# A change to a kernel

A Trainium2 kernel in raw Bass. Each change is traced through the code before it is run; then its result is given, and at the end why.

## The inputs

From the reference program:

~~~python
kernel_name = 'mk_cond_seq_d2_seqx_r2_0f648b'
~~~

The reference program's inputs, by name, type and shape:

~~~text
x: float32 [8, 512, 512]
fside_BxS_0: float32 [8, 512]
cond_1024: float32 [8, 512]
L0_cond_Wq: float32 [512, 512]
L0_cond_bq: float32 [512]
L0_cond_Wk: float32 [512, 512]
L0_cond_bk: float32 [512]
L0_cond_Wv: float32 [512, 512]
L0_cond_bv: float32 [512]
L0_cond_W1: float32 [512, 2048]
L0_cond_b1: float32 [2048]
L0_cond_W2: float32 [2048, 512]
L0_cond_b2: float32 [512]
L0_cond_Wc: float32 [1024, 3072]
L0_cond_bc: float32 [3072]
L0_cond_ln1_g: float32 [512]
L0_cond_ln1_b: float32 [512]
L0_cond_ln2_g: float32 [512]
L0_cond_ln2_b: float32 [512]
L1_cond_norm1_g: float32 [512]
L1_cond_norm1_b: float32 [512]
L1_cond_Wq: float32 [512, 512]
L1_cond_Wk: float32 [512, 512]
L1_cond_Wv: float32 [512, 512]
L1_cond_Wo: float32 [512, 512]
L1_cond_norm2_g: float32 [512]
L1_cond_norm2_b: float32 [512]
L1_cond_W1: float32 [512, 2048]
L1_cond_W2: float32 [2048, 512]
L1_cond_ada_W: float32 [512, 3072]
L1_cond_ada_b: float32 [3072]
~~~

## The kernel

This version passes the check below. Parts that the changes do not touch are left out, as marked.

~~~python
from contextlib import ExitStack
import concourse.bass as bass
import numpy as np
from concourse import mybir
F32 = mybir.dt.float32
F32R = mybir.dt.float32r
ACT = mybir.ActivationFunctionType
ALU = mybir.AluOpType
AX = mybir.AxisListType
B, S, D = 8, 512, 512
P = 128
KC = D // P
TT = S // P
FF = 4 * D
FC = FF // P
H = 16
HD = D // H
HG = P // HD
EPS = 1e-5
SCALE0 = float(D) ** -0.5
SCALE1 = float(HD) ** -0.5
PA, PB, PC, PD = range(4)
TURN_TRANSPOSES = [KC, KC, KC + 3 * H, KC]
W_UNITS = [6, FC, 8, FC]
W_FIRST = [0, 6, 6 + FC, 14 + FC]
def seq(phase, n):
# ... lines 27 to 32 stand in the diff
T_ORDER = [(0, 0), (0, 1), (0, 2), (1, 0), (1, 1)]
for _h in range(H):
    T_ORDER += [x for x in ((_h + 2, 0), (_h + 2, 1), (_h + 1, 2)) if x[0] < H]
T_USE = {x: i for i, x in enumerate(T_ORDER)}
def build(nc, a):
    ctx = ExitStack()
    with ctx:
        def sb(name, shape, dt=F32):
            return ctx.enter_context(nc.sbuf_tensor(name, shape, dt))
        def sem(name):
            return ctx.enter_context(nc.semaphore(name))
        R = sb("pe_operands", [P, 40960], F32R)
# ... lines 45 to 48 left out
        XH, XL = r(32768, KC, S), r(34816, KC, S)
        A_W = [[r(W_SLOT * (2 * w + part), KC, D) for part in range(2)] for w in range(3)]
        A_QH, A_QL, A_KH, A_KL, A_VH, A_VL, A_PH, A_PL = [r(12288 + 2048 * i, 4, 512) for i in range(8)]
# ... lines 52 to 55 left out
        HH = [r(36864 + 1024 * i, 512) for i in range(4)]
        HL = [r(36864 + 1024 * i + 512, 512) for i in range(4)]
        C_W = [[r(W_SLOT * (2 * w + part), KC, D) for part in range(2)] for w in range(4)]
        VS = r(16384, TT, H * 96)
        VSH = VS.rearrange("p t (h c) -> p t h c", c=96)
# ... lines 61 to 64 left out
        PTH = [r(at, TT, S) for at in (27136, 36864)]
        PTL = [r(at, TT, S) for at in (29184, 38912)]
        OTH, OTL = XH, XL
        MM = sb("minus_max_split", [P, 3, TT, 2], F32R)
        ID_R = sb("identity_r", [P, P], F32R)
        F = sb("work", [P, 12288])
        def f(at, *shape):
            ap = F[:, at:at + int(np.prod(shape))]
            return ap if len(shape) == 1 else ap.rearrange("p (a b) -> p a b", b=shape[-1])
        XLN, Y, XRES = f(0, TT, D), f(2048, KC, S), f(4096, TT, D)
        TMP = [f(6144, 512), f(6656, 512)]
        GATE = f(7168, 512)
        A_P = f(7680, TT, S)
        A_VT = [f(9728, 512), f(10240, 512)]
        BV = f(10752, 512)
# ... lines 80 to 90 stand in the diff
        COND_ROWS = F[0:B, 0:1024]
        VEC_ROWS = F[0:104, 1024:1152]
        ID_F = sb("identity", [P, P])
        MINUS_HALF = sb("minus_half", [P, TT])
        COS, SIN = sb("cos", [P, TT, HD]), sb("sin", [P, TT, HD])
        CT = sb("cond_T", [P, 8, B])
        ST_ = sb("silu_T", [P, 4, B])
        SE = sb("silu_exp", [P, 4, B])
        VEC = sb("vectors_T", [P, 104])
        MOD = sb("mod_T", [P, 4, 4, B])
        LN_SCALE = sb("ln_scale", [P, 4, KC, B])
        LN_SHIFT = sb("ln_shift", [P, 4, KC, B])
        STATS = sb("bn_stats", [P, TT, 6])
# ... lines 104 to 114 stand in the diff
            return ap[bass.ds(n, 1)].rearrange("o (t p) d -> p (o t) d", p=P)
        const_ld, vec_done, const_evac, consts = sem("const_loaded"), sem("const_transposed"), sem("const_evacuated"), sem("pool_consts")
        idr_rdy, silu_a = sem("identity_r_ready"), sem("silu_steps")
        modw_ld, modw_done = [sem("mod_weights_0"), sem("mod_weights_1")], sem("mod_products")
        mod_steps, gates_st = sem("mod_steps"), sem("gates_stored")
        gate_evac = sem("gate_evacuated")
        w_ld, w_split = [sem("weights_0"), sem("weights_1")], sem("weights_split")
        xln_ld, ln_v, ln_rstd = sem("ln_input_loaded"), sem("ln_steps"), sem("rstd_ready")
        t_done, t_evac = sem("transposed"), sem("transpose_evacuated")
        y_rdy, xh_rdy, xl_rdy = sem("y_ready"), sem("xh_ready"), sem("xl_ready")
        res_ld, gate_ld, tmp_rdy, res_step, res_done, stored = (
            sem("residual_loaded"), sem("gate_loaded"), sem("branch_ready"), sem("gated"), sem("residual_added"), sem("stored"))
        row_ld = sem("bias_rows_loaded")
        a_qkv, a_qkh, a_evac, a_vhi, a_vlo = sem("a_qkv_done"), sem("a_qk_hi"), sem("a_qkv_evacuated"), sem("a_v_hi"), sem("a_v_lo")
        a_s, a_mx, a_exp, a_pp, a_ppa, a_ppe, a_rs = (sem("a_scores"), sem("a_max"), sem("a_exp"), sem("a_probs_T"),
                                                     sem("a_probs_T_hi"), sem("a_probs_T_lo"), sem("a_row_sum_inv"))
        a_pv = sem("a_attn")
        m_up = {ph: sem(f"up_done_{ph}") for ph in (PB, PD)}
        m_gelu = {ph: sem(f"gelu_{ph}") for ph in (PB, PD)}
        m_hi = {ph: sem(f"hidden_hi_{ph}") for ph in (PB, PD)}
        m_lo = {ph: sem(f"hidden_lo_{ph}") for ph in (PB, PD)}
        m_down = {ph: sem(f"down_done_{ph}") for ph in (PB, PD)}
        b_gelu = sem("b_out_gelu")
# ... lines 138 to 154 stand in the diff
            if not last:
                return phase, n + 1
            return (phase + 1, 0) if phase < PD else None
        def over_sequences(eng, body, phase):
            body(phase, 0, True, False)
            with eng.Fori(1, B - 1) as n:
                body(phase, n, False, False)
            body(phase, B - 1, False, True)
        block = ctx.enter_context(nc.Block())
        @block.sync
        def _(sp):
            sp.dma_start(COND_ROWS[:, 0:512], a["fside"]).then_inc(const_ld, 16)
            sp.dma_start(COND_ROWS[:, 512:1024], a["cond"]).then_inc(const_ld, 16)
            at = 0
            for name in ("bc", "ada_b", "ln1_g", "ln1_b", "ln2_g", "ln2_b", "n1_g", "n1_b", "n2_g", "n2_b", "bq", "bk", "b1"):
                rows = a[name].shape[0] // P
# ... lines 171 to 174 left out
            for g in range(4):
                src = a[("bc", "ada_b")[g // 2]][(0, 3, 2, 5)[g] * D:((0, 3, 2, 5)[g] + 1) * D]
                sp.dma_start(GBIAS[:, g * D:(g + 1) * D], src.partition_broadcast(B)).then_inc(const_ld, 16)
            def load_unit(u):
# ... lines 179 to 182 left out
                if phase in (PA, PC):
                    w = a[(("Wq0", "Wk0", "Wv0"), ("Wq1", "Wk1", "Wv1", "Wo1"))[phase == PC][j // 2]]
                    src = w.rearrange("(k p) n -> p k n", p=P)[:, 2 * (j % 2):2 * (j % 2) + 2, :]
# ... lines 186 to 204 left out
            def load_ln(phase, n):
                if phase > PA:
                    since(sp, stored, 16 * (seq(phase - 1, n) + 1))
                first = isinstance(n, int) and n == 0
# ... lines 209 to 214 left out
                else:
                    sp.wait_ge(t_done, transposes_before(phase, n) - TURN_TRANSPOSES[phase])
                sp.dma_start(XLN, tokens(x_in[phase], n)).then_inc(xln_ld, 16)
            def load_residual(phase, n):
                turn = seq(phase, n)
                since(sp, stored, 16 * turn)
                sp.dma_start(XRES, tokens(x_in[phase], n)).then_inc(res_ld, 16)
                sp.dma_start(GATE, gates_d[phase, bass.ds(n, 1), :].rearrange("o d -> (o d)").partition_broadcast(P)).then_inc(gate_ld, 16)
            sp.wait_ge(modw_done, 12)
            for u in range(2, 6):
                load_unit(u)
            sp.dma_start(XLN, tokens(x_in[PA], 0)).then_inc(xln_ld, 16)
# ... lines 227 to 239 stand in the diff
                if last and phase < PD:
                    for j in range(8 if phase == PB else 2):
                        load_unit(W_FIRST[phase + 1] + j)
                sp.wait_ge(res_done, TT * (seq(phase, n) + 1))
                sp.dma_start(tokens(x_out[phase], n), XRES).then_inc(stored, 16)
                if nxt:
                    load_residual(*nxt)
                if last and phase == PA:
                    sp.dma_start(B2, a["b2"].partition_broadcast(P)).then_inc(row_ld, 16)
            for phase in range(4):
                over_sequences(sp, body, phase)
            sp.wait_ge(stored, 16 * 4 * B)
        @block.gpsimd
        def _(pool):
# ... lines 254 to 261 left out
            def add_residual(phase, n):
                turn = seq(phase, n)
                pool.wait_ge(res_ld, 16 * (turn + 1))
                for t in range(TT):
# ... lines 266 to 270 left out
                    else:
                        pool.wait_ge(tmp_rdy, TT * (turn) + t + 1)
                    pool.tensor_tensor(XRES[:, t], XRES[:, t], TMP[t % 2], ALU.add).then_inc(res_done, 1)
            rstd(0)
            def plain_body(phase, n, first, last):
                nxt = after(phase, n, last)
                if nxt:
                    rstd(seq(*nxt))
                add_residual(phase, n)
            def c_body(phase, n, first, last):
                for u in range(2 * TT):
# ... lines 282 to 308 stand in the diff
        @block.vector
        def _(dve):
            dve.wait_ge(consts, 3)
            dve.tensor_copy(ID_R[:], ID_F[:]).then_inc(idr_rdy, 1)
            dve.wait_ge(vec_done, 1)
            dve.tensor_copy(CT[:], PS[:, 0, 0:64].rearrange("p (k b) -> p k b", b=B)).then_inc(const_evac, 1)
# ... lines 315 to 317 left out
            dve.tensor_scalar(SE[:], SE[:], 1.0, None, ALU.add).then_inc(silu_a, 1)
            dve.wait_ge(silu_a, 2)
            dve.reciprocal(SE[:], SE[:]).then_inc(silu_a, 1)
# ... lines 321 to 345 left out
            for layer in range(2):
                dve.wait_ge(modw_done, 6 * layer + 6)
                for half in range(2):
# ... lines 349 to 351 left out
                    src = PS[:, 1 + layer, 64 * half:64 * half + 64].rearrange("p (v b) -> p v b", b=B)
# ... lines 353 to 445 left out
            def mlp_body(phase, n, first, last):
# ... lines 447 to 471 left out
                for t in range(TT):
                    tmp_free(turn, t)
                    if phase == PB:
                        dve.tensor_tensor(TMP[t % 2], PS[:, t, :], B2, ALU.add).then_inc(tmp_rdy, 1)
                    else:
                        dve.tensor_tensor(TMP[t % 2], PS[:, t, :], GATE, ALU.mult).then_inc(tmp_rdy, 1)
            def c_body(phase, n, first, last):
                turn = seq(phase, n)
                nxt = after(phase, n, last)
                if first:
                    dve.wait_ge(const_ld, 16 * N_CONST)
                    dve.wait_ge(m_down[PB], FC * B)
# ... lines 484 to 495 stand in the diff
                    if u == 0:
                        since(dve, c_oadd, H * n)
                    dve.tensor_tensor(dst, src, COS[:, t].unsqueeze(1).broadcast_to([P, H, HD]), ALU.mult).then_inc(c_rot, 1)
                    dve.tensor_tensor(rot[:, :, 0:HD // 2], src[:, :, 1::2],
                                      SIN[:, t, 0:HD // 2].unsqueeze(1).broadcast_to([P, H, HD // 2]), ALU.mult).then_inc(c_rot, 1)
                    dve.wait_ge(c_rot, 16 * n + 2 * u + 2)
                    dve.tensor_tensor(rot[:, :, HD // 2:HD], src[:, :, 0::2],
                                      SIN[:, t, HD // 2:HD].unsqueeze(1).broadcast_to([P, H, HD // 2]), ALU.mult).then_inc(c_evac, 1)
                def stack(h):
                    i = h % 2
                    dve.wait_ge(t_done, transposes_c(n, h - 2, 1))
                    cols = slice(h * HD, (h + 1) * HD)
                    for x, (src, st, hi2, lo) in enumerate(((QF, QS[i], slice(0, 2), slice(64, 96)), (KF, KS[i], slice(0, 3, 2), slice(32, 64)))):
                        out = st.rearrange("p t (c d) -> p t c d", d=HD)[:, :, hi2, :]
# ... lines 510 to 521 stand in the diff
                    dve.tensor_scalar(MM[:, h % 3, :, 0], MX1[:, h % 3], -1.0, None, ALU.mult).then_inc(c_mm, 1)
                    dve.wait_ge(c_mm, 2 * (H * n + h) + 1)
                    dve.scalar_tensor_tensor(MM[:, h % 3, :, 1], MX1[:, h % 3], -1.0, MM[:, h % 3, :, 0].bitcast(F32),
# ... lines 525 to 572 stand in the diff
                for t in range(TT):
                    dve.wait_ge(c_wo, TT * n + t + 1)
                    tmp_free(turn, t)
                    dve.tensor_tensor(TMP[t % 2], PS[:, t, :], GATE, ALU.mult).then_inc(tmp_rdy, 1)
# ... lines 577 to 579 left out
        def _(act):
            act.wait_ge(const_evac, 1)
            act.activation(SE[:], CT[:, 4:8], ACT.Exp, scale=-1.0).then_inc(silu_a, 1)
            def evacuate_y(phase, n):
                turn = seq(phase, n)
                since(act, xl_rdy, KC * turn)
                for k in range(KC):
                    act.wait_ge(t_done, transposes_before(phase, n) - KC + k + 1)
                    act.activation(Y[:, k], PS[:, 6 + k % 2, :], ACT.Identity,
# ... lines 589 to 597 stand in the diff
            evacuate_y(PA, 0)
            split_x(PA, 0, None)
            def a_body(phase, n, first, last):
                nxt = after(phase, n, last)
                since(act, a_s, TT * n)
                for u in range(2 * KC):
                    hi, vec = ((A_QH, VECQ), (A_KH, VECK))[u // KC]
                    k = u % KC
                    act.wait_ge(a_qkv, 12 * n + u + 1)
                    act.activation(hi[:, k], PS[:, u % 4, :], ACT.Identity, bias=VEC[:, vec + k:vec + k + 1]).then_inc(a_qkh, 1)
                since(act, a_pv, TT * n)
# ... lines 609 to 614 left out
                for s in range(TT):
                    act.wait_ge(a_mx, 8 * n + 2 * s + 2)
                    act.activation(A_P[:, s], PS[:, s, :], ACT.Exp, bias=NB[:, s:s + 1], scale=SCALE0,
                                   accum_out=SM[:, s:s + 1]).then_inc(a_exp, 1)
                for s in range(TT):
                    act.wait_ge(a_pp, TT * n + s + 1)
                    act.activation(A_PH[:, s], PS[:, 4 + s % 2, :], ACT.Identity).then_inc(a_ppa, 1)
                if nxt:
                    split_x(*nxt, (phase, n))
            def mlp_body(phase, n, first, last):
                nxt = after(phase, n, last)
                for j in range(FC):
                    act.wait_ge(m_up[phase], FC * n + j + 1)
# ... lines 628 to 634 stand in the diff
                    since(act, m_down[phase], FC * n + j - 3)
                    act.activation(HH[j % 4], HID[j % 4], ACT.Identity).then_inc(m_hi[phase], 1)
                    if j == 10 and nxt:
                        evacuate_y(*nxt)
                if nxt:
                    split_x(*nxt, (phase, n))
                if phase == PB:
                    for t in range(TT):
                        act.wait_ge(tmp_rdy, TT * seq(phase, n) + t + 1)
                        act.activation(TMP[t % 2], TMP[t % 2], ACT.Gelu).then_inc(b_gelu, 1)
            def c_body(phase, n, first, last):
                nxt = after(phase, n, last)
# ... lines 647 to 655 stand in the diff
                def evacuate_q(h):
                    since(act, c_st, 64 * n + TT * max(h - 2, 0))
                    evacuate(h, 0, 96, QT[h % 3][0:96])
                def evacuate_k(h):
                    evacuate(h, 1, 96, KT[h % 3][0:96])
# ... lines 661 to 710 stand in the diff
        @block.tensor
        def _(pe):
            def product(out, x, w, start, stop):
                (xh, xl), (wh, wl) = x, w
                pe.matmul(out, xh, wh, start=start, stop=False)
                pe.matmul(out, xh, wl, start=False, stop=False)
                return pe.matmul(out, xl, wh, start=False, stop=stop)
            pe.wait_ge(const_ld, 16 * N_CONST)
            pe.wait_ge(consts, 3)
            for k in range(8):
                pe.transpose(PS[:, 0, B * k:B * k + B], COND_ROWS[:, P * k:P * k + P], ID_F[0:B, 0:B])
# ... lines 722 to 724 left out
            for blk in range(12):
# ... lines 726 to 732 left out
                if is_gate:
                    g = 2 * layer + (v > 2)
                    for k in range(kn):
                        mm = pe.matmul(PS[0:B, 3 + g, :], c[:, k, :], w[:, k, :], start=k == 0, stop=k == kn - 1)
                else:
                    at = [x for x in range(6) if x not in ((0, 3), (2, 5))[layer]].index(v)
                    for fc in range(KC):
                        o = PS[:, 1 + layer, 32 * at + B * fc:32 * at + B * fc + B]
                        for k in range(kn):
                            mm = pe.matmul(o, w[:, k, P * fc:P * fc + P], c[:, k, :], start=k == 0, stop=k == kn - 1)
                mm.then_inc(modw_done, 1)
            def transpose_x(phase, n):
                turn = seq(phase, n)
                pe.wait_ge(ln_v, LN_STEPS * (turn + 1))
                for k in range(KC):
                    since(pe, y_rdy, KC * turn + k - 1)
                    for t in range(TT):
                        mm = pe.transpose(PS[:, 6 + k % 2, P * t:P * t + P], XLN[:, t, P * k:P * k + P], ID_F[:])
# ... lines 751 to 753 left out
            def a_body(phase, n, first, last):
# ... lines 755 to 758 left out
                for u in range(2 * KC):
# ... lines 760 to 764 left out
                    wh, wl = A_W[u // KC]
                    for k in range(KC):
                        if u == 0:
                            pe.wait_ge(xl_rdy, KC * turn + k + 1)
                        cols = slice(P * fc, P * fc + P)
                        mm = product(PS[:, u % 4, :], (wh[:, k, cols], wl[:, k, cols]), (XH[:, k], XL[:, k]), k == 0, k == KC - 1)
                    mm.then_inc(a_qkv, 1)
                for t in range(TT):
                    pe.wait_ge(a_evac, 12 * n + 8 + t - 3)
                    wh, wl = A_W[2]
                    for k in range(KC):
                        cols = slice(P * t, P * t + P)
                        mm = product(PS[:, t, :], (XH[:, k, cols], XL[:, k, cols]), (wh[:, k], wl[:, k]), k == 0, k == KC - 1)
                    mm.then_inc(a_qkv, 1)
                for s in range(TT):
                    pe.wait_ge(a_evac, 12 * n + 8 + s + 1)
                    for k in range(KC):
                        cols = slice(P * s, P * s + P)
                        mm = product(PS[:, s, :], (A_QH[:, k, cols], A_QL[:, k, cols]), (A_KH[:, k], A_KL[:, k]), k == 0, k == KC - 1)
# ... lines 784 to 786 left out
                def transpose_p(s):
                    pe.wait_ge(a_exp, TT * n + s + 1)
                    since(pe, a_ppe, TT * n + s - 1)
                    for t in range(TT):
                        mm = pe.transpose(PS[:, 4 + s % 2, P * t:P * t + P], A_P[:, s, P * t:P * t + P], ID_F[:])
                    mm.then_inc(a_pp, 1)
                def attend(s):
                    pe.wait_ge(a_ppe, TT * n + s + 1)
                    if s == 0:
                        pe.wait_ge(a_vlo, TT * n + TT)
                    for t in range(TT):
                        cols = slice(P * t, P * t + P)
                        mm = product(PS[:, s, :], (A_PH[:, s, cols], A_PL[:, s, cols]), (A_VH[:, t], A_VL[:, t]), t == 0, t == TT - 1)
                    mm.then_inc(a_pv, 1)
# ... lines 801 to 806 left out
            def mlp_body(phase, n, first, last):
                turn = seq(phase, n)
                nxt = after(phase, n, last)
                def up(j):
# ... lines 811 to 816 left out
                    for k in range(KC):
                        if j == 0:
                            pe.wait_ge(xl_rdy, KC * turn + k + 1)
                        mm = product(PS[:, 4 + j % 2, :], (wh[:, k], wl[:, k]), (XH[:, k], XL[:, k]), k == 0, k == KC - 1)
                    mm.then_inc(m_up[phase], 1)
                def down(j):
                    pe.wait_ge(m_lo[phase], FC * n + j + 1)
                    _, w = w_chunk(phase, j)
                    for t in range(TT):
                        if j == 0:
                            pe.wait_ge(tmp_rdy, TT * (turn - 1) + t + 1)
                        cols = slice(P * t, P * t + P)
                        mm = product(PS[:, t, :], (HH[j % 4][:, cols], HL[j % 4][:, cols]), w, j == 0, j == FC - 1)
                    mm.then_inc(m_down[phase], 1)
                up(0)
                for j in range(FC):
                    if j + 1 < FC:
# ... lines 834 to 836 left out
                        transpose_x(*nxt)
            def c_body(phase, n, first, last):
                turn = seq(phase, n)
# ... lines 840 to 857 stand in the diff
                    if use < 2:
                        since(pe, y_rdy, KC * (turn + 1))
                    else:
                        pe.wait_ge(t_evac, 48 * n + use - 1)
                    return PS[:, 6 + use % 2, :].bitcast(F32R)
                def transpose_qk(h, what):
# ... lines 864 to 866 left out
                    for t in range(TT):
                        mm = pe.transpose(bank[0:96, P * t:P * t + P], st[:, t], ID_R[:])
                    mm.then_inc(t_done, 1)
                def transpose_m(h):
                    bank = transpose_bank(h, 2)
                    pe.wait_ge(c_mm, 2 * (H * n + h) + 2)
                    for t in range(TT):
                        mm = pe.transpose(bank[0:2, P * t:P * t + P], MM[:, h % 3, t], ID_R[:])
                    mm.then_inc(t_done, 1)
                def scores(h, s):
                    e = TT * h + s
# ... lines 878 to 884 stand in the diff
                def scores_t(h, t):
# ... lines 886 to 891 stand in the diff
                    if t == 0:
                        since(pe, c_oadd, H * n + h)
                    pe.wait_ge(c_pl, 64 * n + TT * h + t + 1)
                    v = VS[:, t, 96 * h:96 * h + 96]
                    pe.matmul(PS[0:96, 5, :], v, PTH[h % 2][:, t], start=t == 0, stop=False)
# ... lines 897 to 952 stand in the diff
    "x": "x", "fside": "fside_BxS_0", "cond": "cond_1024",
    "Wq0": "L0_cond_Wq", "bq": "L0_cond_bq", "Wk0": "L0_cond_Wk", "bk": "L0_cond_bk", "Wv0": "L0_cond_Wv", "bv": "L0_cond_bv",
    "W1_0": "L0_cond_W1", "b1": "L0_cond_b1", "W2_0": "L0_cond_W2", "b2": "L0_cond_b2", "Wc": "L0_cond_Wc", "bc": "L0_cond_bc",
# ... lines 956 to 960 left out
def rope_tables():
    inv = (1.0 / 10000.0 ** (np.arange(0, HD, 2, dtype=np.float32) / np.float32(HD))).astype(np.float32)
    freqs = np.outer(np.arange(S, dtype=np.float32), inv).astype(np.float32)
# ... lines 964 to 977 left out
~~~

## The check

Each version is built for the chip and then run in the instruction-level simulator with its race detector on. The run must end, and the outputs must be finite and agree with the reference within bounds. A version can fail by a data race, a semaphore race, a deadlock, NaN or inf, wrong values, a read of memory that it has not written, or a refusal by the build. The simulator fills memory that was never written with NaN and refuses most reads of bytes that still belong to an earlier tile.

## Change 1, to the kernel above

~~~diff
--- before.py
+++ after.py
@@ -27,6 +27,8 @@
     return n + B * phase
 def transposes_before(phase, n):
     return KC + sum([KC * B, KC * B, (KC + 3 * H) * B][:phase]) + TURN_TRANSPOSES[phase] * n
+QKV_BANK = [4, 5, 2, 3]
+QKV_FREE = [1, 1, 3, 4]
 N_CONST = 21
 LN_STEPS = 14
 MOD_STEPS = 16
@@ -80,11 +82,11 @@
         HID = [f(7680 + 512 * i, 512) for i in range(4)]
         B2 = f(9728, 512)
         KF, QF = XLN, Y
-        PE = [f(7680 + 512 * i, 512) for i in range(3)]
-        DEN = [f(9216, 512), f(9728, 512)]
-        OA = [f(10240, 512), f(10752, 512)]
-        SL, RC = f(11264, 512), f(11776, 512)
-        ROT = [SL, RC]
+        PE = [f(7680 + 512 * i, 512) for i in range(TT)]
+        OA = [f(9728, 512), f(10240, 512)]
+        ROT = [f(10752, 512), f(11264, 512)]
+        SLD = [F[64 * (i % 2):64 * (i % 2) + 64, 10752 + 512 * (i // 2):11264 + 512 * (i // 2)] for i in range(4)]
+        RC = f(11776, 512)
         STAGE = sb("weight_stage", [P, 2, 1024])
         STAGE_W = [F[:, 4096 * i:4096 * (i + 1)] for i in range(2)]
         GROW, GBIAS = F[0:B, 8192:10240], F[0:B, 10240:12288]
@@ -104,11 +106,14 @@
         MV = sb("mean_var", [P, TT, 2])
         VEPS, RSTD = sb("var_eps", [P, TT]), sb("rstd", [P, TT])
         MX, NB, SM, RS = sb("row_max", [P, 4]), sb("minus_scaled_max", [P, 4]), sb("row_sum", [P, 4]), sb("row_sum_inv", [P, 4])
+        DEN = sb("denominators", [P, 2, HG, S // P])
+        DENI = sb("denominators_inv", [P, 2, HG, S // P])
         MX1 = sb("row_max_heads", [P, 3, TT])
         PS = ctx.enter_context(nc.psum_tensor("psum", [P, 8, 512], F32))
         VECQ, VECK, VECB1 = 80, 84, 88
         x_mid = [nc.dram_tensor(f"x_after_{c}", (B, S, D), F32, kind="Internal").ap() for c in "abc"]
         gates_d = nc.dram_tensor("gates", (4, B, D), F32, kind="Internal").ap()
+        den_rows, inv_rows = (nc.dram_tensor(x, (2, HG, S), F32, kind="Internal").ap() for x in ("denominator_rows", "inverse_rows"))
         x_in = [a["x"], *x_mid]
         x_out = [*x_mid, a["out"]]
         def tokens(ap, n):
@@ -138,17 +143,19 @@
         c_ones, c_qkv, c_rot, c_evac, c_rope, c_vhi = sem("c_ones"), sem("c_qkv_done"), sem("c_rot_steps"), sem("c_qkv_evacuated"), sem("c_rope"), sem("c_v_hi")
         c_stack, c_s, c_max, c_mm, c_st, c_exp = sem("c_stacks"), sem("c_scores"), sem("c_max"), sem("c_minus_max"), sem("c_scores_T"), sem("c_exp")
         c_phd, c_pha, c_pl = sem("c_probs_hi_dve"), sem("c_probs_hi_act"), sem("c_probs_lo")
-        c_o, c_ocp, c_oadd, c_rc, c_on, c_oh, c_ol = (sem("c_attn"), sem("c_attn_copied"), sem("c_attn_summed"), sem("c_denominator_inv"),
-                                                     sem("c_attn_normalised"), sem("c_attn_hi"), sem("c_attn_lo"))
-        c_wo, c_woe = sem("c_out_done"), sem("c_out_evacuated")
+        c_o, c_ocp, c_oadd, c_on, c_oh, c_ol = (sem("c_attn"), sem("c_attn_copied"), sem("c_attn_summed"), sem("c_attn_normalised"), sem("c_attn_hi"), sem("c_attn_lo"))
+        c_wo, c_wok = sem("c_out_done"), sem("c_out_chunk_done")
+        c_den, c_dencp, c_deni, c_denst, c_rcld = ([sem(f"c_denominators_stored_{q}") for q in range(HG)], sem("c_denominators_compact"), sem("c_denominators_inverted"),
+                                          sem("c_denominators_inv_stored"), sem("c_denominators_inv_rows"))
         def since(eng, semaphore, value):
             if not isinstance(value, int) or value > 0:
                 eng.wait_ge(semaphore, value)
-        def operand_free(eng, phase, n):
-            if phase < 0:
-                return
-            s, per = [(a_qkv, 12), (m_up[PB], FC), (c_wo, TT), (m_up[PD], FC)][phase]
-            since(eng, s, per * n + per)
+        def operand_free(eng, phase, n, k):
+            if phase == PC and k < KC - 1:
+                since(eng, c_wok, (KC - 1) * n + k + 1)
+            else:
+                s, per = [(a_qkv, 12), (m_up[PB], FC), (c_wo, TT), (m_up[PD], FC)][phase]
+                since(eng, s, per * n + per)
         def transposes_c(n, h, what):
             return transposes_before(PC, n) + (T_USE[h, what] + 1 if h >= 0 else 0)
         def after(phase, n, last):
@@ -227,13 +234,34 @@
             sp.wait_ge(gates_st, 16)
             load_residual(PA, 0)
             sp.dma_start(BV, a["bv"].partition_broadcast(P)).then_inc(row_ld, 16)
+            def denominators(n, h):
+                g, q = h // HG, h % HG
+                sp.wait_ge(c_ocp, H * n + h + 1)
+                sp.dma_start(den_rows[g % 2, q:q + 1, :], SLD[h % 4][32:33, :]).then_inc(c_den[q], 16)
+                if q == HG - 1:
+                    since(sp, c_deni, KC * n + g - 1)
+                    for s_ in c_den:
+                        sp.wait_ge(s_, 16 * (KC * n + g + 1))
+                    sp.dma_start(DEN[:, g % 2], den_rows[g % 2].rearrange("q (p i) -> p q i", i=S // P)).then_inc(c_dencp, 16)
+                    sp.wait_ge(c_deni, KC * n + g + 1)
+                    sp.dma_start(inv_rows[g % 2].rearrange("q (p i) -> p q i", i=S // P), DENI[:, g % 2]).then_inc(c_denst, 16)
+                    sp.wait_ge(c_denst, 16 * (KC * n + g + 1))
+                    since(sp, c_on, KC * n + g)
+                    for r_ in range(HG):
+                        sp.dma_start(RC[HD * r_:HD * r_ + HD], inv_rows[g % 2, r_].partition_broadcast(HD)).then_inc(c_rcld, 16)
             def body(phase, n, first, last):
                 if first and phase in (PB, PD):
                     for j in range(2, 6):
                         load_unit(W_FIRST[phase] + j)
                 nxt = after(phase, n, last)
+                if phase == PC:
+                    for h in range(11):
+                        denominators(n, h)
                 if nxt:
                     load_ln(*nxt)
+                if phase == PC:
+                    for h in range(11, H):
+                        denominators(n, h)
                 if first and phase in (PB, PD):
                     for j in range(6, FC):
                         load_unit(W_FIRST[phase] + j)
@@ -282,27 +310,21 @@
                     dst = (QF, KF)[u // TT][:, u % TT]
                     pool.wait_ge(c_evac, 12 * n + u + 1)
                     pool.tensor_tensor(dst, dst, ROT[u % 2], ALU.add).then_inc(c_rope, 1)
-                for h in range(H + 1):
-                    if h >= HG and (h % HG == 1 or h == H):
-                        g = (h - 1) // HG - 1 if h < H else KC - 1
-                        pool.wait_ge(c_rc, KC * n + g + 1)
-                        pool.tensor_tensor(OA[g % 2], OA[g % 2], RC, ALU.mult).then_inc(c_on, 1)
-                    if h < H:
-                        for t in range(TT):
-                            if t < 3:
-                                pool.wait_ge(c_phd, 48 * n + 3 * h + t + 1)
-                            else:
-                                pool.wait_ge(c_pha, H * n + h + 1)
-                            pool.tensor_tensor(PTL[h % 2][:, t], PE[(TT * h + t) % 3], PTH[h % 2][:, t].bitcast(F32),
-                                               ALU.subtract).then_inc(c_pl, 1)
+                def low(g):
+                    pool.wait_ge(c_oh, KC * n + g + 1)
+                    pool.tensor_tensor(OTL[:, g], OA[g % 2], OTH[:, g].bitcast(F32), ALU.subtract).then_inc(c_ol, 1)
+                for h in range(H):
+                    for t in range(TT):
+                        hi_done = c_pha if t % 2 == 0 else c_phd
+                        pool.wait_ge(hi_done, 32 * n + 2 * h + t // 2 + 1)
+                        pool.tensor_tensor(PTL[h % 2][:, t], PE[t], PTH[h % 2][:, t].bitcast(F32), ALU.subtract).then_inc(c_pl, 1)
+                    if h in (7, 11, 15):
+                        low(h // HG - 1)
                     if h == 14:
                         nxt = after(phase, n, last)
                         if nxt:
                             rstd(seq(*nxt))
-                    if h >= HG and (h % HG == 1 or h == H):
-                        g = (h - 1) // HG - 1 if h < H else KC - 1
-                        pool.wait_ge(c_oh, KC * n + g + 1)
-                        pool.tensor_tensor(OTL[:, g], OA[g % 2], OTH[:, g].bitcast(F32), ALU.subtract).then_inc(c_ol, 1)
+                low(KC - 1)
                 add_residual(phase, n)
             for phase in range(4):
                 over_sequences(pool, c_body if phase == PC else plain_body, phase)
@@ -484,12 +506,12 @@
                     for i in range(3):
                         dve.memset(KT[i][96:98].bitcast(F32), 1.0).then_inc(c_ones, 1)
                     for t in range(TT):
-                        dve.memset(VSH[:, t, :, 64:96].bitcast(F32), 1.0).then_inc(c_ones, 1)
+                        dve.memset(VSH[:, t, :, HD:64].bitcast(F32), 1.0).then_inc(c_ones, 1)
                 since(dve, c_on, KC * n)
                 for u in range(2 * TT):
                     t = u % TT
                     dst = (QF, KF)[u // TT][:, t].rearrange("p (h d) -> p h d", d=HD)
-                    src = PS[:, u % 4, :].rearrange("p (h d) -> p h d", d=HD)
+                    src = PS[:, QKV_BANK[t], :].rearrange("p (h d) -> p h d", d=HD)
                     rot = ROT[u % 2].rearrange("p (h d) -> p h d", d=HD)
                     dve.wait_ge(c_qkv, 12 * n + u + 1)
                     since(dve, c_rope, 8 * n + u - 1)
@@ -510,12 +532,12 @@
                         dve.tensor_copy(out, src[:, :, cols].unsqueeze(2).broadcast_to([P, TT, 2, HD])).then_inc(c_stack, 1)
                         dve.wait_ge(c_stack, 4 * (H * n + h) + 2 * x + 1)
                         dve.tensor_tensor(st[:, :, lo], src[:, :, cols], st[:, :, 0:HD].bitcast(F32), ALU.subtract).then_inc(c_stack, 1)
-                def maxima(h):
-                    since(dve, c_mm, 2 * (H * n + max(h - 2, 0)))
-                    for s in range(TT):
-                        e = TT * h + s
-                        dve.wait_ge(c_s, 64 * n + e + 1)
-                        dve.reduce_max(MX1[:, h % 3, s:s + 1], PS[:, e % 2, :], AX.X).then_inc(c_max, 1)
+                def maximum(h, s):
+                    if s == 0:
+                        since(dve, c_mm, 2 * (H * n + max(h - 2, 0)))
+                    e = TT * h + s
+                    dve.wait_ge(c_s, 64 * n + e + 1)
+                    dve.reduce_max(MX1[:, h % 3, s:s + 1], PS[:, e % 2, :], AX.X).then_inc(c_max, 1)
                 def minus_max(h):
                     dve.wait_ge(c_max, 64 * n + TT * h + TT)
                     dve.wait_ge(t_done, transposes_c(n, h - 3, 2))
@@ -525,48 +547,73 @@
                                              ALU.mult, ALU.subtract).then_inc(c_mm, 1)
                 def sum_head(h):
                     g, q = h // HG, h % HG
-                    rows = slice(HD * q, HD * (q + 1))
-                    dve.wait_ge(c_ocp, 2 * (H * n + h) + 2)
                     if q == 0:
                         since(dve, c_ol, KC * n + g - 1)
-                    dve.tensor_tensor(OA[g % 2][rows], PS[0:HD, 5, :], SL[rows], ALU.add).then_inc(c_oadd, 1)
-                    if q == HG - 1:
-                        since(dve, c_on, KC * n + g)
-                        dve.reciprocal(RC, DEN[g % 2]).then_inc(c_rc, 1)
+                    dve.wait_ge(c_ocp, H * n + h + 1)
+                    dve.tensor_tensor(OA[g % 2][HD * q:HD * (q + 1)], PS[64:96, 5, :], SLD[h % 4][0:HD], ALU.add).then_inc(c_oadd, 1)
+                def invert(g):
+                    dve.wait_ge(c_dencp, 16 * (KC * n + g + 1))
+                    since(dve, c_denst, 16 * (KC * n + g - 1))
+                    dve.reciprocal(DENI[:, g % 2], DEN[:, g % 2]).then_inc(c_deni, 1)
+                def normalise(g):
+                    dve.wait_ge(c_rcld, 64 * (KC * n + g + 1))
+                    dve.wait_ge(c_oadd, H * n + HG * (g + 1))
+                    dve.tensor_tensor(OA[g % 2], OA[g % 2], RC, ALU.mult).then_inc(c_on, 1)
+                def v_low(t):
+                    dve.wait_ge(c_vhi, TT * n + t + 1)
+                    dve.tensor_tensor(VSH[:, t, :, 0:HD], PS[:, QKV_BANK[t], :].rearrange("p (h d) -> p h d", d=HD),
+                                      VSH[:, t, :, 64:96].bitcast(F32), ALU.subtract).then_inc(c_evac, 1)
+                def prob_hi(h, t):
+                    dve.wait_ge(c_exp, 64 * n + TT * h + t + 1)
+                    if t == 1:
+                        since(dve, c_o, H * n + h - 1)
+                    dve.tensor_copy(PTH[h % 2][:, t], PE[t]).then_inc(c_phd, 1)
                 dve.wait_ge(c_rope, 8 * n + 8)
                 stack(0)
+                v_low(0)
                 stack(1)
-                for t in range(TT):
-                    dve.wait_ge(c_vhi, TT * n + t + 1)
-                    dve.tensor_tensor(VSH[:, t, :, HD:2 * HD], PS[:, t, :].rearrange("p (h d) -> p h d", d=HD),
-                                      VSH[:, t, :, 0:HD].bitcast(F32), ALU.subtract).then_inc(c_evac, 1)
-                maxima(0)
+                v_low(1)
+                maximum(0, 0)
+                maximum(0, 1)
+                v_low(2)
+                maximum(0, 2)
+                maximum(0, 3)
                 minus_max(0)
+                v_low(3)
                 stack(2)
-                maxima(1)
-                for h in range(H + 1):
-                    if h + 1 < H:
-                        minus_max(h + 1)
+                for s in range(TT):
+                    maximum(1, s)
+                minus_max(1)
+                for h in range(H + 2):
+                    if h >= 2:
+                        sum_head(h - 2)
+                    if h < H:
+                        prob_hi(h, 1)
+                    if h + 2 < H:
+                        maximum(h + 2, 0)
+                        maximum(h + 2, 1)
+                    if h in (6, 10, 14):
+                        invert((h - 6) // HG)
+                    if h in (7, 11, 15):
+                        normalise((h - 7) // HG)
+                    if h < H:
+                        prob_hi(h, 3)
+                    if h + 2 < H:
+                        maximum(h + 2, 2)
+                        maximum(h + 2, 3)
                     if h + 3 < H:
                         stack(h + 3)
-                    if h < H:
-                        for t in range(3):
-                            e = TT * h + t
-                            dve.wait_ge(c_exp, 64 * n + e + 1)
-                            if t == 0:
-                                since(dve, c_o, H * n + h - 1)
-                            dve.tensor_copy(PTH[h % 2][:, t], PE[e % 3]).then_inc(c_phd, 1)
                     if h + 2 < H:
-                        maxima(h + 2)
-                    if h >= 1:
-                        sum_head(h - 1)
+                        minus_max(h + 2)
                     if h == 14 and nxt:
                         ln_stats(seq(*nxt))
-                    if h == 15 and nxt:
+                    if h == 16 and nxt:
                         ln_norm(seq(*nxt))
+                invert(KC - 1)
                 if last:
                     for j in range(2):
                         split_chunk(PD, j)
+                normalise(KC - 1)
                 if nxt:
                     split_x(seq(*nxt))
                 dve.wait_ge(gate_ld, 16 * (turn + 1))
@@ -589,9 +636,9 @@
                                    scale=LN_SCALE[:, phase, k, bass.ds(n, 1)], bias=LN_SHIFT[:, phase, k, bass.ds(n, 1)]).then_inc(y_rdy, 1)
             def split_x(phase, n, prev):
                 turn = seq(phase, n)
-                if prev:
-                    operand_free(act, *prev)
                 for k in range(KC):
+                    if prev:
+                        operand_free(act, *prev, k)
                     act.wait_ge(y_rdy, KC * turn + k + 1)
                     act.activation(XH[:, k], Y[:, k], ACT.Identity).then_inc(xh_rdy, 1)
             act.wait_ge(mod_steps, MOD_STEPS)
@@ -628,7 +675,6 @@
                     since(act, m_lo[phase], FC * n + j - 3)
                     if first and phase == PD and j == 0:
                         act.wait_ge(c_pl, 64 * B)
-                        act.wait_ge(c_rc, KC * B)
                     bias = VEC[:, VECB1 + j:VECB1 + j + 1] if phase == PB else 0.0
                     act.activation(HID[j % 4], PS[:, 4 + j % 2, :], ACT.Gelu, bias=bias).then_inc(m_gelu[phase], 1)
                     act.wait_ge(m_gelu[phase], FC * n + j + 1)
@@ -647,9 +693,9 @@
                 if first:
                     act.wait_ge(m_down[PB], FC * B)
                 since(act, c_o, H * n)
-                for t in range(TT):
+                def v_hi(t):
                     act.wait_ge(c_qkv, 12 * n + 8 + t + 1)
-                    act.activation(VSH[:, t, :, 0:HD], PS[:, t, :].rearrange("p (h d) -> p h d", d=HD), ACT.Identity).then_inc(c_vhi, 1)
+                    act.activation(VSH[:, t, :, 64:96], PS[:, QKV_BANK[t], :].rearrange("p (h d) -> p h d", d=HD), ACT.Identity).then_inc(c_vhi, 1)
                 def evacuate(h, what, rows, dst):
                     act.wait_ge(t_done, transposes_c(n, h, what))
                     act.activation(dst, PS[0:rows, 6 + T_USE[h, what] % 2, :], ACT.Identity).then_inc(t_evac, 1)
@@ -661,50 +707,59 @@
                 def evacuate_m(h):
                     evacuate(h, 2, 2, QT[h % 3][96:98])
                 def copy_out(h):
-                    g, q = h // HG, h % HG
-                    rows = slice(HD * q, HD * (q + 1))
                     act.wait_ge(c_o, H * n + h + 1)
-                    if q == 0:
-                        since(act, c_rc, KC * n + g - 1)
-                    act.activation(DEN[g % 2][rows], PS[64:96, 5, :], ACT.Identity).then_inc(c_ocp, 1)
                     since(act, c_oadd, H * n + h - 3)
+                    since(act, c_den[h % HG], 16 * (KC * n + h // HG))
                     if h == 0:
                         act.wait_ge(c_rope, 8 * n + 8)
-                    act.activation(SL[rows], PS[HD:2 * HD, 5, :], ACT.Identity).then_inc(c_ocp, 1)
+                    act.activation(SLD[h % 4], PS[0:64, 5, :], ACT.Identity).then_inc(c_ocp, 1)
                 def normalised_hi(g):
                     act.wait_ge(c_on, KC * n + g + 1)
                     act.activation(OTH[:, g], OA[g % 2], ACT.Identity).then_inc(c_oh, 1)
+                def exponential(h, t):
+                    e = TT * h + t
+                    act.wait_ge(c_st, 64 * n + e + 1)
+                    since(act, c_pl, 64 * n + e - 3)
+                    if h == 0 and t == 0 and first:
+                        act.wait_ge(m_lo[PB], FC * B)
+                    act.activation(PE[t], PS[:, 2 + e % 3, :], ACT.Exp, scale=SCALE1).then_inc(c_exp, 1)
+                def prob_hi(h, t):
+                    act.wait_ge(c_exp, 64 * n + TT * h + t + 1)
+                    if t == 0:
+                        since(act, c_o, H * n + h - 1)
+                    act.activation(PTH[h % 2][:, t], PE[t], ACT.Identity).then_inc(c_pha, 1)
+                v_hi(0)
+                v_hi(1)
                 evacuate_q(0)
                 evacuate_k(0)
+                v_hi(2)
+                v_hi(3)
                 evacuate_m(0)
                 evacuate_q(1)
                 evacuate_k(1)
-                for h in range(H + 1):
+                for h in range(H + 2):
                     if h < H:
-                        for t in range(TT):
-                            if t == 0 and h + 2 < H:
-                                evacuate_q(h + 2)
-                            if t == 1 and h + 2 < H:
-                                evacuate_k(h + 2)
-                            if t == 2 and h + 1 < H:
-                                evacuate_m(h + 1)
-                            e = TT * h + t
-                            act.wait_ge(c_st, 64 * n + e + 1)
-                            since(act, c_pl, 64 * n + max(e - 2, 0))
-                            if h == 0 and t == 0 and first:
-                                act.wait_ge(m_lo[PB], FC * B)
-                            act.activation(PE[e % 3], PS[:, 2 + e % 3, :], ACT.Exp, scale=SCALE1).then_inc(c_exp, 1)
-                    if h >= 1:
-                        copy_out(h - 1)
+                        exponential(h, 0)
+                    if h >= 2:
+                        copy_out(h - 2)
                     if h < H:
-                        act.wait_ge(c_exp, 64 * n + TT * h + TT)
-                        since(act, c_o, H * n + h - 1)
-                        act.activation(PTH[h % 2][:, 3], PE[(TT * h + 3) % 3], ACT.Identity).then_inc(c_pha, 1)
-                    if h >= HG and h % HG == 1:
-                        normalised_hi(h // HG - 1)
+                        exponential(h, 1)
+                        prob_hi(h, 0)
+                    if h + 2 < H:
+                        evacuate_q(h + 2)
+                        evacuate_k(h + 2)
+                    if h < H:
+                        exponential(h, 2)
+                        exponential(h, 3)
+                        prob_hi(h, 2)
+                    if h + 1 < H:
+                        evacuate_m(h + 1)
+                    if h in (7, 11, 15):
+                        normalised_hi((h - 7) // HG)
+                if nxt:
+                    evacuate_y(*nxt)
                 normalised_hi(KC - 1)
                 if nxt:
-                    evacuate_y(*nxt)
                     split_x(*nxt, (phase, n))
             for phase in range(4):
                 over_sequences(act, (a_body, mlp_body, c_body, mlp_body)[phase], phase)
@@ -840,18 +895,20 @@
                 nxt = after(phase, n, last)
                 if first:
                     pe.wait_ge(w_split, 2 * W_FIRST[PD])
-                for u in range(3 * TT):
+                def project(u):
                     t = u % TT
                     if u >= 4:
                         pe.wait_ge(c_evac, 12 * n + u - 3)
                     else:
-                        pe.wait_ge(tmp_rdy, TT * (turn - 1) + t + 1)
+                        pe.wait_ge(tmp_rdy, TT * (turn - 1) + QKV_FREE[u])
+                        if first and u < 2:
+                            pe.wait_ge(m_gelu[PB], FC * B)
                     wh, wl = C_W[u // TT]
                     for k in range(KC):
                         if u == 0:
                             pe.wait_ge(xl_rdy, KC * turn + k + 1)
                         cols = slice(P * t, P * t + P)
-                        mm = product(PS[:, t, :], (XH[:, k, cols], XL[:, k, cols]), (wh[:, k], wl[:, k]), k == 0, k == KC - 1)
+                        mm = product(PS[:, QKV_BANK[t], :], (XH[:, k, cols], XL[:, k, cols]), (wh[:, k], wl[:, k]), k == 0, k == KC - 1)
                     mm.then_inc(c_qkv, 1)
                 def transpose_bank(h, what):
                     use = T_USE[h, what]
@@ -878,7 +935,7 @@
                     if s == 0:
                         pe.wait_ge(t_evac, 48 * n + T_USE[h, 1] + 1)
                     if e < 2:
-                        pe.wait_ge(c_evac, 12 * n + 12)
+                        pe.wait_ge(tmp_rdy, TT * turn)
                     else:
                         pe.wait_ge(c_max, 64 * n + e - 1)
                     pe.matmul(PS[:, e % 2, :], QT[h % 3][0:96, P * s:P * s + P], KT[h % 3][0:96], start=True, stop=True).then_inc(c_s, 1)
@@ -886,6 +943,8 @@
                     e = TT * h + t
                     if t == 0:
                         pe.wait_ge(t_evac, 48 * n + T_USE[h, 2] + 1)
+                    if e == 0:
+                        pe.wait_ge(c_evac, 12 * n + 12)
                     since(pe, c_exp, 64 * n + max(e - 2, 0))
                     pe.matmul(PS[:, 2 + e % 3, :], KT[h % 3][0:98, P * t:P * t + P], QT[h % 3][0:98], start=True, stop=True).then_inc(c_st, 1)
                 def attend(h, t):
@@ -897,56 +956,67 @@
                     mm = pe.matmul(PS[0:96, 5, :], v, PTL[h % 2][:, t], start=False, stop=t == TT - 1)
                     if t == TT - 1:
                         mm.then_inc(c_o, 1)
+                for u in range(10):
+                    project(u)
                 if first:
                     pe.wait_ge(c_ones, 7)
                 transpose_qk(0, 0)
                 transpose_qk(0, 1)
-                for s in range(TT):
-                    scores(0, s)
+                project(10)
+                scores(0, 0)
+                scores(0, 1)
+                project(11)
+                scores(0, 2)
+                scores(0, 3)
                 transpose_m(0)
                 transpose_qk(1, 0)
                 transpose_qk(1, 1)
                 for s in range(TT):
                     scores(1, s)
-                for h in range(H):
-                    if h + 2 < H:
+                for h in range(H + 1):
+                    ahead = h + 2 < H
+                    if h < H:
+                        scores_t(h, 0)
+                        scores_t(h, 1)
+                    if ahead:
                         transpose_qk(h + 2, 0)
-                    scores_t(h, 0)
-                    if h + 2 < H:
                         transpose_qk(h + 2, 1)
-                    scores_t(h, 1)
+                    if h < H:
+                        scores_t(h, 2)
+                    if h >= 1:
+                        attend(h - 1, 0)
+                    if ahead:
+                        scores(h + 2, 0)
+                        scores(h + 2, 1)
+                    if h >= 1:
+                        attend(h - 1, 1)
+                    if h < H:
+                        scores_t(h, 3)
+                    if ahead:
+                        scores(h + 2, 2)
                     if h + 1 < H:
                         transpose_m(h + 1)
-                    scores_t(h, 2)
-                    if h + 2 < H:
-                        scores(h + 2, 0)
-                    scores_t(h, 3)
-                    if h + 2 < H:
-                        scores(h + 2, 1)
-                    if h >= 1:
-                        attend(h - 1, 0)
-                        attend(h - 1, 1)
-                    if h + 2 < H:
-                        scores(h + 2, 2)
                     if h >= 1:
                         attend(h - 1, 2)
+                    if ahead:
+                        scores(h + 2, 3)
+                    if h >= 1:
                         attend(h - 1, 3)
-                    if h + 2 < H:
-                        scores(h + 2, 3)
-                for t in range(TT):
-                    attend(H - 1, t)
                 if nxt:
                     pe.wait_ge(t_evac, 48 * n + 48)
                     transpose_x(*nxt)
                 pe.wait_ge(c_exp, 64 * n + 64)
+                pe.wait_ge(c_max, 64 * n + 64)
                 wh, wl = C_W[3]
-                for t in range(TT):
-                    for k in range(KC):
-                        if t == 0:
-                            pe.wait_ge(c_ol, KC * n + k + 1)
+                for k in range(KC):
+                    pe.wait_ge(c_ol, KC * n + k + 1)
+                    for t in range(TT):
                         cols = slice(P * t, P * t + P)
                         mm = product(PS[:, t, :], (OTH[:, k, cols], OTL[:, k, cols]), (wh[:, k], wl[:, k]), k == 0, k == KC - 1)
-                    mm.then_inc(c_wo, 1)
+                        if k == KC - 1:
+                            mm.then_inc(c_wo, 1)
+                        elif t == TT - 1:
+                            mm.then_inc(c_wok, 1)
             for phase in range(4):
                 over_sequences(pe, (a_body, mlp_body, c_body, mlp_body)[phase], phase)
 _INS = {
~~~

### Trace

**1. Hunks, in order.**
- `QKV_BANK = [4,5,2,3]`: PSUM banks of the C projections; `QKV_FREE = [1,1,3,4]`: the `tmp_rdy` counts that the first four of them wait for.
- F map: `PE` four slots (7680..9728), `OA` 9728..10752, `ROT` and `SLD` 10752..11776, `RC` 11776..12288.
- New SBUF `DEN`, `DENI`; new DRAM `den_rows`, `inv_rows`; semaphores `c_den[4]`, `c_dencp`, `c_deni`, `c_denst`, `c_rcld`, `c_wok`; `c_rc`, `c_woe` go. `operand_free` gains `k`.
- SP: `denominators(n, h)`, split 0..10 / 11..15 around `load_ln`.
- Pool: no multiply; `low(g)` at h = 7, 11, 15 and the end.
- DVE: V columns become [lo, ones, hi]; loop reordered; `invert`, `normalise`, half of the high parts.
- ACT: the other high parts, one `copy_out` of 64 rows, `evacuate_y` earlier; the PD wait on `c_rc` goes.
- PE: projections in new banks, attention reordered, output product with k outermost.

**2. Space and F map.** R is 163840 B, F 49152, STAGE 8192: 221184. The printed small tensors (identities 1024, rope 1024, CT/ST/SE 512, VEC 416, MOD 512, LN 1024, MM 96, statistics and the rest about 288) and the new 2 × 128 B give about 226336, against 229376 before the DMA scratch is taken off. Lines 45–64 are partly left out, but the visible ones there are views of R. Growth is 256 B. `PE` equals HID's range exactly. `OA[0]` lies on B2, which DVE reads before it writes OA; PE's `tmp_rdy` waits in `project` and then DVE's `c_qkv` waits cover those reads.

**3. Does the V layout agree?** `attend` writes `PS[0:96,5]`: rows 0:32 low, 32:64 denominator, 64:96 high. `copy_out` copies `PS[0:64,5]` to `SLD[h%4]`, starting at partition 0 or 64. `sum_head` adds `PS[64:96,5]` and `SLD[..][0:HD]`; SP sends `[32:33]`, a denominator row. One input is PSUM and one SBUF, so the vector page's two-SBUF-input clause does not apply. The ones memset covers `HD:64`; `c_ones` still counts 3+4 = 7.

**4. Denominator round trip, n = 0, g = 0.** Heads 0..3 increment `c_den[0..3]` once each; SP waits 16 on each, then loads `DEN[:,0]` as [128,4,4] from (4,512) with i = 4. DVE `invert(0)` waits `c_dencp` 16; SP waits `c_deni` 1, stores, waits `c_denst` 16, and issues four RC loads to 64. `normalise(0)` waits 64. The Trainium skill's DMA page says only the full increment shows landed data; every wait here is for a full sum, and another group's RC loads start only after `c_on`. RC quarter r_ receives head q = r_, matching `OA` rows `HD*q`.

**5. Is a buffer of the trip reused early?** At g = 2, `den_rows[0]` is rewritten after SP has passed `c_deni` ≥ 1, behind DEN's load. `inv_rows[0]` is rewritten after SP's g = 1 wait `c_on` ≥ 1, behind all RC reads. DEN waits `c_deni` ≥ g-1, DENI `c_denst` ≥ 16(g-1). SLD slot 0 at h = 4 waits `c_oadd` ≥ 1 and `c_den[0]` ≥ 16. ROT of the next sequence comes after DVE's own `normalise(3)`, whose `c_rcld` follows every SLD store; h = 0 waits `c_rope`. All closed.

**6. Does blocking SP stall the loop?** SP stops in `denominators(3)` until `invert(0)` at DVE h = 6. Before that DVE needs `copy_out(4)`, which needs `c_den[0]` ≥ 16, from `denominators(0)`. `copy_out(8)` needs `denominators(4)`, after the block clears. At h = 7 ACT waits in `normalised_hi(0)` for `normalise(0)`; DVE before it needs `c_exp` of (7,1) and scores of head 9, whose evacuations ACT has issued already that trip. No cycle.

**7. Is `load_ln` between heads 10 and 11 safe?** Lines 209–214 are left out. The XLN region is KF, last read by `stack(15)` at DVE h = 12; up to there DVE needs groups 0 and 1 only, served before `load_ln`. `invert(2)` at h = 14 needs `denominators(11)`, behind `load_ln`, which that point has allowed. `copy_out(12..14)` need stores 8..10, `copy_out(15)` store 11. On the last sequence `split_chunk(PD, j)` needs SP's `load_unit`, after `denominators(15)`; that needs `invert(3)`, placed before `split_chunk`, and `c_on` ≥ 4n+3 from h = 15. The RC loads are already issued. Closed.

**8. Probabilities.** ACT does t = 0, 2, DVE t = 1, 3; pool waits `32n+2h+t//2+1` on the matching one: values 2h+1, 2h+2 on each. `exponential` waits `c_pl` ≥ e-3, so e-4 is subtracted and slot t is free; DVE's read precedes by pool's wait. PTH waits `c_o` ≥ h-1 on both engines; PTL follows through pool's wait.

**9. Loop order, middle trip h = 8.** PE: `scores_t(8,0)` needs `evacuate_m(8)`, end of ACT trip 7, fed by PE trip 7. `attend(7,0)` needs `c_oadd` ≥ 7, that is `sum_head(6)`, first in DVE trip 8, from `copy_out(6)` after `exponential(8,0)`. `scores(10,0)` needs `c_max` ≥ 39, `maximum(9,2)` of DVE trip 7. The pool's `low(0)` waits `c_oh` after all four head-7 subtractions, enough for `exponential(8,3)` (`c_pl` ≥ 32). Transposes follow T_ORDER on both PE and ACT. At h = 14 pool's `rstd` waits statistics at the end of DVE trip 14, which needs only earlier lows. The last PE trip is 16, ACT and DVE run to 17. No cycle.

**10. PSUM banks.** `project(0)` and `(1)` write banks 4 and 5: previously read by `Exp` (PE waited `c_exp` 64n+64) and by `sum_head(15)`, earlier on DVE than the awaited `tmp_rdy`; on the first trip `m_gelu` covers them. Banks 2 and 3 wait TMP t = 2, 3. `scores` in banks 0, 1 wait `tmp_rdy` TT*turn. `scores_t` waits `c_evac` 12n+12 before bank 2. The product into banks 0..3 waits `c_exp` and the added `c_max`. Bank 5: ACT reads, DVE waits `c_ocp`, PE waits `c_oadd`. The PSUM page's collision rule is met.

**11. Start of a sequence.** PE runs `project(0..9)`, transposes head 0, then `project(10)`. ACT takes `v_hi(0)`, `v_hi(1)`, head 0, then `v_hi(2)`. DVE's `v_low(2)` comes after `maximum(0,1)`; PE issued `project(10)` before those scores. `project(11)` waits `c_evac` ≥ 8, K's last. Runs through.

**12. Output product.** Four groups are open at once, but in four different banks, so one `start` does not clear another's bits. `c_wok` gains 3 per sequence, matching `(KC-1)*n+k+1`; k = 3 uses `c_wo` 4n+4. XL's split depends on ACT's XH step by a line left out, whose call takes only `turn`. `evacuate_y` before `normalised_hi(3)` needs `transpose_x`, which PE issues before waiting `c_ol`. No cycle.

**13. PD entry.** Of phase C's buffers HID now overlaps only PE, whose last readers precede `c_pl` 64*B, still awaited. DEN has moved out, so dropping `c_rc` loses nothing.

**14. Weighing.** No fault was met. The riskiest new access is the RC broadcast load over a buffer `normalise` reads; `since(sp, c_on, KC*n + g)` closes it. What remains is in lines left out, chiefly `load_ln`'s waits. The forecast is a pass.

Verdict before the run: it passes the check (chance of passing: 83 in 100).

### Result

The version passed the check.

## Why change 1 passed

A near version failed with a semaphore race:

~~~text
SemaphoreRace: Activation (I-5912) waits for semaphore $177 c_denominators_stored >= 16, which can be met by SP (I-288) (incremented it to 16) and also by SP (I-294) (incremented it to 64): on hardware the wait may pass after either.
~~~

From that version to this one:

~~~diff
--- before.py
+++ after.py
@@ -146,5 +146,5 @@
         c_o, c_ocp, c_oadd, c_on, c_oh, c_ol = (sem("c_attn"), sem("c_attn_copied"), sem("c_attn_summed"), sem("c_attn_normalised"), sem("c_attn_hi"), sem("c_attn_lo"))
         c_wo, c_wok = sem("c_out_done"), sem("c_out_chunk_done")
-        c_den, c_dencp, c_deni, c_denst, c_rcld = (sem("c_denominators_stored"), sem("c_denominators_compact"), sem("c_denominators_inverted"),
+        c_den, c_dencp, c_deni, c_denst, c_rcld = ([sem(f"c_denominators_stored_{q}") for q in range(HG)], sem("c_denominators_compact"), sem("c_denominators_inverted"),
                                           sem("c_denominators_inv_stored"), sem("c_denominators_inv_rows"))
         def since(eng, semaphore, value):
@@ -238,8 +238,9 @@
                 g, q = h // HG, h % HG
                 sp.wait_ge(c_ocp, H * n + h + 1)
-                sp.dma_start(den_rows[g % 2, q:q + 1, :], SLD[h % 4][32:33, :]).then_inc(c_den, 16)
+                sp.dma_start(den_rows[g % 2, q:q + 1, :], SLD[h % 4][32:33, :]).then_inc(c_den[q], 16)
                 if q == HG - 1:
-                    sp.wait_ge(c_den, 16 * (H * n + h + 1))
                     since(sp, c_deni, KC * n + g - 1)
+                    for s_ in c_den:
+                        sp.wait_ge(s_, 16 * (KC * n + g + 1))
                     sp.dma_start(DEN[:, g % 2], den_rows[g % 2].rearrange("q (p i) -> p q i", i=S // P)).then_inc(c_dencp, 16)
                     sp.wait_ge(c_deni, KC * n + g + 1)
@@ -709,5 +710,5 @@
                     act.wait_ge(c_o, H * n + h + 1)
                     since(act, c_oadd, H * n + h - 3)
-                    since(act, c_den, 16 * (H * n + h - 3))
+                    since(act, c_den[h % HG], 16 * (KC * n + h // HG))
                     if h == 0:
                         act.wait_ge(c_rope, 8 * n + 8)
~~~

The tightest spot is the reuse of an `SLD` slot. SP stores `SLD[h % 4][32:33, :]` to `den_rows` by DMA, and ACT overwrites the same slot four heads later, so ACT must know that this one store has finished.

In the near version all four stores of a group incremented one `c_den`, and ACT waited with `since(act, c_den, 16 * (H * n + h - 3))`. At h = 4 that is 16. Several stores could be in flight, so a later head's increment could meet the wait. The message names this: the wait for >= 16 can be met by SP (I-288) and also by SP (I-294). The DMA page gives the same rule for the chip: two DMAs in flight on one semaphore can fill each other's count, and completion is not FIFO per issuing engine.

Here each q has its own semaphore: `.then_inc(c_den[q], 16)` against `since(act, c_den[h % HG], 16 * (KC * n + h // HG))`. At h = 4 the wait is `c_den[0]` >= 16, which only head 0's store can meet. Head 4's store cannot run early, since it waits for `c_ocp` >= 5, which follows ACT's wait. Before loading `DEN`, SP also waits for all four at `16 * (KC * n + g + 1)`.

The trace in hindsight. The forecast was right. Steps 4 and 5 decided it: one 16 on each of `c_den[0..3]`, and "SLD slot 0 at h = 4 waits `c_oadd` ≥ 1 and `c_den[0]` ≥ 16". Step 5 did not say why four semaphores are needed, and step 14 ranked the `RC` load as riskiest; the near run points to the `SLD` store instead.

Steps 2 and 7 rested partly on left-out lines, those among 45–64 and the waits of `load_ln`; step 12 on a left-out line behind `XL`. The pass settles these for the check, as it does space and deadlock; it settles nothing about the chip.

To carry over. When a change adds DMAs that several engines wait on, check that each wait value can be met only by the DMA meant: DMAs in flight together need a semaphore each, a wait between them, or a wait for their full sum, as on `c_rcld`.
